# A change to a kernel

A Trainium2 kernel in raw Bass. Each change is traced through the code before it is run; then its result is given, and at the end why.

## The inputs

The reference program's inputs, by name, type and shape:

~~~text
x: float32 [12500, 128]
src: int32 [200000]
dst: int32 [200000]
edge_attr_9: float32 [200000, 9]
edge_weight: float32 [200000]
L0_gnn_Wq1: float32 [128, 128]
L0_gnn_bq1: float32 [128]
L0_gnn_Wk1: float32 [128, 128]
L0_gnn_bk1: float32 [128]
L0_gnn_Wv1: float32 [128, 128]
L0_gnn_bv1: float32 [128]
L0_gnn_We1: float32 [1, 128]
L0_gnn_Ws1: float32 [128, 128]
L0_gnn_bs1: float32 [128]
L0_gnn_Wq2: float32 [128, 128]
L0_gnn_bq2: float32 [128]
L0_gnn_Wk2: float32 [128, 128]
L0_gnn_bk2: float32 [128]
L0_gnn_Wv2: float32 [128, 128]
L0_gnn_bv2: float32 [128]
L0_gnn_We2: float32 [1, 128]
L0_gnn_Ws2: float32 [128, 128]
L0_gnn_bs2: float32 [128]
L1_gnn_w0: float32 [32, 1, 32]
L1_gnn_w1: float32 [32, 1, 32]
L1_gnn_w2: float32 [32, 1, 32]
L1_gnn_w3: float32 [32, 1, 32]
L1_gnn_w4: float32 [32, 1, 32]
~~~

## The kernel

This version passes the check below. Parts that the changes do not touch are left out, as marked.

~~~python
from contextlib import ExitStack
from math import factorial
import numpy as np
import concourse.bass as bass
from concourse import mybir
ALU = mybir.AluOpType
ACT = mybir.ActivationFunctionType
AX = mybir.AxisListType
F32 = mybir.dt.float32
BF16 = mybir.dt.bfloat16
I32 = mybir.dt.int32
P = 128
D = 128
H = 4
# ... lines 15 to 21 stand in the diff
MW = 352
NCOEF = 13
BIG = 1e38
KEY = 1e33
EPS = 1e-5
SCALE = float(1.0 / np.sqrt(np.float32(CH)))
CLAMPED = "the block numbers are clamped to 0 .. blocks - 1 where they are made"
def ceil_div(a, b):
    return (a + b - 1) // b
def sizes(n_nodes, n_edges):
    nb = ceil_div(n_nodes, P)
    nt = ceil_div(n_edges, C * P)
    groups = ceil_div(nt + nb - 1, NCH)
    groups += groups % 2
    return nb + nb % 2, nt, groups, ceil_div(groups * NCH, P)
def blocks_per_batch(nbe):
    return max(k for k in range(1, 8) if nbe % (2 * k) == 0 and nbe // k >= 6)
def wigner_112():
    def ratio(a, b):
        return float(a) / float(b)
    def coeff(j1, m1, j2, m2, j3, m3):
        vmin = int(max(-j1 + j2 + m3, -j1 + m1, 0))
        vmax = int(min(j2 + j3 + m1, j3 - j1 + j2, j3 + m3))
        f = lambda n: factorial(round(n))
        c = ((2.0 * j3 + 1.0) * ratio(f(j3 + j1 - j2) * f(j3 - j1 + j2) * f(j1 + j2 - j3) * f(j3 + m3) * f(j3 - m3),
                                         f(j1 + j2 + j3 + 1) * f(j1 - m1) * f(j1 + m1) * f(j2 - m2) * f(j2 + m2))) ** 0.5
        s = 0
        for v in range(vmin, vmax + 1):
            s += (-1) ** (v + j2 + m2) * ratio(f(j2 + j3 + m1 - v) * f(j1 - m1 + v),
                                                  f(v) * f(j3 - j1 + j2 - v) * f(j3 + m3 - v) * f(v + j1 - j2 - m3))
        return float(c * s)
    def basis(l):
        q = np.zeros((2 * l + 1, 2 * l + 1), dtype=np.complex128)
        for m in range(-l, 0):
            q[l + m, l + abs(m)] = 1 / np.sqrt(2)
            q[l + m, l - abs(m)] = -1j / np.sqrt(2)
        q[l, l] = 1
        for m in range(1, l + 1):
            q[l + m, l + abs(m)] = (-1) ** m / np.sqrt(2)
            q[l + m, l - abs(m)] = 1j * (-1) ** m / np.sqrt(2)
# ... lines 62 to 69 left out
def build(nc, x_p, src_t, dst_t, dlast, ew_t, attr_t, weights, out):
    n_rows = x_p.shape[0]
    n_nodes = weights["n_nodes"]
    n_edges = weights["n_edges"]
    NBE, NT, G, NBLK = sizes(n_nodes, n_edges)
# ... lines 75 to 77 left out
        return nc.dram_tensor(name, shape, dt, kind="Internal").ap()
# ... lines 79 to 87 left out
    with ExitStack() as top:
        def sem(name):
            return top.enter_context(nc.semaphore(name))
# ... lines 91 to 94 left out
        step_tables(nc, sem, locals())
        att = attention_sems(sem)
        with ExitStack() as mid:
# ... lines 98 to 101 left out
            node_phase(nc, sem, env, 0)
            attention_pass(nc, env, 0)
            node_phase(nc, sem, env, 1)
            attention_pass(nc, env, 1)
            node_phase(nc, sem, env, 2)
        with ExitStack() as mid:
            mtab = mid.enter_context(nc.sbuf_tensor("mtab", [P, NBE * MW], F32))
            env = dict(locals())
            message_pass(nc, sem, env)
            final_phase(nc, sem, env)
def step_tables(nc, sem, env):
# ... lines 113 to 121 left out
    with ExitStack() as c:
# ... lines 123 to 155 left out
        consts = sem("pre_consts"); consts0 = sem("pre_consts0"); dl_in = sem("pre_last"); cd = sem("pre_calc")
        bt = sem("pre_bt"); br = sem("pre_br"); bout = sem("pre_bout")
        gat = [sem(f"pre_gather{q}") for q in range(2)]
        rf = sem("pre_rowsf"); tr = sem("pre_tr"); ev = sem("pre_ev")
        atc = sem("pre_attr"); coz = sem("pre_coef"); tw = sem("pre_two")
        st = [sem(f"pre_store{q}") for q in range(2)]
# ... lines 162 to 165 left out
        def _(pool):
# ... lines 167 to 174 left out
            for k in range(NBLK):
                if k >= 2:
                    pool.wait_ge(tr, C * (k - 1))
# ... lines 178 to 198 left out
        def _(pe):
# ... lines 200 to 204 left out
            for k in range(NBLK):
                q = k % 2
                pe.wait_ge(rf, 3 * (k + 1))
                for r in range(C):
# ... lines 209 to 220 left out
                    last.then_inc(tr, 1)
        @block.scalar
        def _(act):
            for n in range(NBLK * C):
                k, r = n // C, n % C
                act.wait_ge(tr, n + 1)
# ... lines 227 to 233 left out
        def _(dve):
# ... lines 235 to 263 left out
            for k in range(NBLK):
                q = k % 2
                dve.wait_ge(gat[q], 64 * (k // 2 + 1))
                if k:
                    dve.wait_ge(tr, C * k)
# ... lines 269 to 275 left out
                for r in range(C):
                    dve.wait_ge(tr, C * k + r + 1)
# ... lines 278 to 299 left out
def node_phase(nc, sem, env, kind):
# ... lines 301 to 303 left out
    W = env["weights"]
# ... lines 305 to 307 left out
    with ExitStack() as c:
        def sb(nm, shape, dt=F32):
            return c.enter_context(nc.sbuf_tensor(name + nm, shape, dt))
        we_o = sb("we_o", [P, D]) if kind else None
        if kind < 2:
            we_q = sb("we_q", [P, D])
            wqe = sb("wqe", [P, D + H])
            bqe = sb("bqe", [P, D + H])
            w3 = sb("w3", [P, 3 * D])
            b3 = sb("b3", [P, 3 * D])
            wt = sb("wt", [P, 2, D])
            hT = sb("hT", [P, 2, D])
            kvs = sb("kvs", [P, 2, KB, 3 * D])
            pT = c.enter_context(nc.psum_tensor(name + "pT", [P, 2, 512], F32))
            pq = c.enter_context(nc.psum_tensor(name + "pq", [P, 2, 512], F32))
            pk = c.enter_context(nc.psum_tensor(name + "pk", [P, 2, 512], F32))
        if kind != 1:
            xin = sb("xin", [P, 2, KB, D])
            stat = sb("stat", [P, 2, KB, 6])
            mv = sb("mv", [P, 2, KB, 2])
            sd = sb("sd", [P, 2, KB])
            rs = sb("rs", [P, 2, KB])
            nb = sb("nb", [P, 2, KB])
        if kind:
            sin = sb("sin", [P, 2, KB, D])
            den = sb("den", [P, KB, H])
            rec = sb("rec", [P, KB, H])
            pwr = sb("pwr", [P, KB, H])
            t1 = sb("t1", [P, KB, D])
            t2 = sb("t2", [P, KB, D])
            t3 = sb("t3", [P, KB, D])
# ... lines 339 to 349 stand in the diff
        k_aggr = min(max(1, (KB - 1) // 3), KB - 1)
        k_norm = min(k_aggr + 3, KB - 1)
        loads = {0: 1, 1: 1, 2: 2}[kind]
        block = c.enter_context(nc.Block())
        def rows(ap, m, q):
            return ap[bass.ds((2 * m + q) * (KB * P), KB * P), :].rearrange("(k p) n -> p k n", p=P)
        def done(m, q, k):
            return (2 * m + q) * KB + (k + 1)
        def following(m, q):
            return (m, 1) if q == 0 else (m + 1, 0)
        def whole(eng, batch):
            batch(0, 0, 0, False)
            batch(0, 1, 1, False)
            with eng.Fori(1, HB - 1) as m:
                batch(m, 0, 2, False)
                batch(m, 1, 2, False)
            batch(HB - 1, 0, 2, False)
            batch(HB - 1, 1, 2, True)
        @block.sync
        def _(sp):
            if kind < 2:
                l = kind + 1
                def row(ap):
                    return ap.rearrange("(a n) -> a n", a=1).partition_broadcast(P)
                sp.dma_start(wqe[:, 0:D], W[f"Wq{l}"]).then_inc(wl, 16)
                sp.dma_start(bqe[:, 0:D], row(W[f"bq{l}"])).then_inc(wl, 16)
                for i, k in enumerate("kvs"):
                    sp.dma_start(w3[:, i * D:(i + 1) * D], W[f"W{k}{l}"]).then_inc(wl, 16)
                    sp.dma_start(b3[:, i * D:(i + 1) * D], row(W[f"b{k}{l}"])).then_inc(wl, 16)
                sp.dma_start(we_q[:, :], W[f"We{l}"].partition_broadcast(P)).then_inc(wl, 16)
            if kind > 0:
                sp.dma_start(we_o[:, :], W[f"We{kind}"].partition_broadcast(P)).then_inc(wl, 16)
            def batch(m, q, n, last):
                if n == 2:
                    sp.wait_ge(hr, done(m - 1, q, KB - 1))
                    sp.nop(nofuse=True)
                if kind != 1:
                    sp.dma_start(xin[:, q, :, :], rows(env["x_p"], m, q)).then_inc(xl[q], 16)
                if kind > 0:
                    sp.dma_start(sin[:, q, :, :], rows(env["skip_d"][kind - 1], m, q)).then_inc(xl[q], 16)
            whole(sp, batch)
        @block.gpsimd
        def _(pool):
            def batch(m, q, n, last):
                if kind < 2:
                    pool.wait_ge(kd, done(m, q, KB - 1))
                    pool.nop(nofuse=True)
                    pool.dma_start(rows(env["kv_d"][kind], m, q), kvs[:, q, :, 0:2 * D]).then_inc(st[q], 16)
                    pool.dma_start(rows(env["skip_d"][kind], m, q), kvs[:, q, :, 2 * D:3 * D]).then_inc(st[q], 16)
                else:
                    pool.wait_ge(hr, done(m, q, KB - 1))
# ... lines 401 to 407 left out
        def _(pe):
            if kind == 2:
                return
            def turn(m, q, k, first):
                i = (q * KB + k) % 2
                pe.wait_ge(hr, done(m, q, k))
                if not first:
                    pe.wait_ge(hs, done(m, q, k - 2))
                pe.transpose(pT[:, i, 0:D], h[:, q, k, :], ident[:, :]).then_inc(tt, 1)
            def project(m, q, k, first):
                i = (q * KB + k) % 2
                pe.wait_ge(hs, done(m, q, k))
                if not first:
                    pe.wait_ge(qd, done(m, q, k - 2))
                pe.matmul(pk[:, i, 0:3 * D], hT[:, i, :], w3[:, :], start=True, stop=True)
                pe.matmul(pq[:, i, 0:D + H], hT[:, i, :], wqe[:, :], start=True, stop=True).then_inc(mm, 1)
            def batch(m, q, n, last):
                for k in range(KB):
                    if k + 1 < KB:
                        turn(m, q, k + 1, n == 0 and k == 0)
                    elif not last:
                        turn(*following(m, q), 0, n == 0 and KB == 1)
                    project(m, q, k, n * KB + k < 2)
            pe.wait_ge(wx, 4)
            turn(0, 0, 0, True)
            whole(pe, batch)
        def deviations(act, m, q):
            act.wait_ge(ch, (2 * m + q) * per + (N_ROWS + N_STAT))
            act.activation(sd[:, q, :], mv[:, q, :, 1], ACT.Sqrt, bias=eps[:, 0:1]).then_inc(sq, 1)
        def normalise(act, m, q, n):
            act.wait_ge(ch, (2 * m + q) * per + per)
            if kind == 0 and n == 2:
                act.wait_ge(tt, done(m - 1, q, KB - 1))
            if kind == 2 and n == 2:
                act.wait_ge(st[q], m * 32)
            for k in range(KB):
                s, b = rs[:, q, k:k + 1], nb[:, q, k:k + 1]
                if kind == 0:
                    act.activation(h[:, q, k, :], xin[:, q, k, :], ACT.Relu, scale=s, bias=b).then_inc(hr, 1)
                else:
                    act.activation(h[:, q, k, 0:MUL], x1[:, q, k, 0:MUL], ACT.Relu, scale=s, bias=b)
                    act.activation(h[:, q, k, MUL:D].rearrange("p (i u) -> p i u", i=3),
                                   x1[:, q, k, MUL:D].rearrange("p (u i) -> p i u", i=3), ACT.Relu,
# ... lines 451 to 457 stand in the diff
                    normalise(act, m, q, n)
                    return
                for k in range(KB):
                    if kind == 0 and k == k_norm and not last:
                        deviations(act, *following(m, q))
                    i = (q * KB + k) % 2
                    act.wait_ge(tt, done(m, q, k))
                    if n * KB + k >= 2:
                        act.wait_ge(mm, done(m, q, k - 2))
                    act.activation(hT[:, i, :], pT[:, i, 0:D], ACT.Copy).then_inc(hs, 1)
                if kind == 0 and not last:
                    normalise(act, *following(m, q), min(n + 1, 2))
            if kind == 0:
                deviations(act, 0, 0)
                normalise(act, 0, 0, 0)
# ... lines 473 to 479 stand in the diff
                dve.tensor_tensor(wt[:, 1, :], bqe[:, 0:D], we_q[:, :], ALU.mult).then_inc(wx, 1)
                dve.wait_ge(wx, 2)
                dve.tensor_reduce(wqe[:, D:D + H], wt[:, 0, :].rearrange("p (h c) -> p h c", h=H), AX.X, ALU.add).then_inc(wx, 1)
                dve.tensor_reduce(bqe[:, D:D + H], wt[:, 1, :].rearrange("p (h c) -> p h c", h=H), AX.X, ALU.add).then_inc(wx, 1)
                dve.wait_ge(wx, 4)
            def heads(ap):
                return ap.rearrange("p k (h c) -> p k h c", h=H)
            def steps(m, q, n):
                def after(k):
                    dve.wait_ge(ch, (2 * m + q) * per + k)
                def tab(col, w):
                    return otab[:, bass.ds((2 * m + q) * (KB * OW), KB * OW)].rearrange("p (k w) -> p k w", w=OW)[:, :, col:col + w]
                def denominators():
                    dve.wait_ge(xl[q], (m + 1) * (16 * loads))
                    if n:
                        after(0)
                    dve.tensor_scalar(den[:, :, :], tab(D, H), 1e-30, None, ALU.max).then_inc(ch, 1)
                def reciprocals():
                    after(1)
                    dve.reciprocal(rec[:, :, :], den[:, :, :]).then_inc(ch, 1)
                def weight_sums():
                    after(2)
                    dve.tensor_tensor(pwr[:, :, :], tab(D + H, H), rec[:, :, :], ALU.mult).then_inc(ch, 1)
                def v_part():
                    r4 = rec[:, :, :].unsqueeze(3).to_broadcast((P, KB, H, CH))
                    dve.tensor_tensor(heads(t1[:, :, :]), heads(tab(0, D)), r4, ALU.mult).then_inc(ch, 1)
                def e_part():
                    after(3)
# ... lines 508 to 510 left out
                def both():
                    after(5)
                    if kind == 1 and n:
                        dve.wait_ge(hr, (2 * m + q) * KB)
                    dve.tensor_tensor(t3[:, :, :], t1[:, :, :], t2[:, :, :], ALU.add).then_inc(ch, 1)
                def with_skip():
                    after(6)
                    if kind == 1:
                        if n == 2:
                            dve.wait_ge(tt, done(m - 1, q, KB - 1))
                        dve.tensor_tensor(h[:, q, :, :], t3[:, :, :], sin[:, q, :, :], ALU.add).then_inc(hr, KB)
# ... lines 522 to 528 left out
                def stats():
                    if kind == 0:
                        dve.wait_ge(xl[q], (m + 1) * (16 * loads))
# ... lines 532 to 543 left out
                def inverse():
                    dve.wait_ge(sq, 2 * m + (q + 1))
# ... lines 546 to 556 left out
            def evacuate(m, q, k, n):
                i = (q * KB + k) % 2
                dve.wait_ge(mm, done(m, q, k))
                if k == 0 and n == 2:
                    dve.wait_ge(st[q], m * 32)
                dve.tensor_tensor(kvs[:, q, k, :], pk[:, i, 0:3 * D], b3[:, :], ALU.add).then_inc(kd, 1)
                dve.tensor_tensor(qtab[:, bass.ds(((2 * m + q) * KB + k) * QW, D + H)], pq[:, i, 0:D + H], bqe[:, :],
                                  ALU.add).then_inc(qd, 1)
# ... lines 565 to 567 left out
                        step()
                    return
                ahead = [] if last else steps(*following(m, q), min(n + 1, 2))
                for k in range(KB):
                    for place, step in ahead:
                        if place == k:
                            step()
                    evacuate(m, q, k, n)
            if kind < 2:
                for _, step in steps(0, 0, 0):
                    step()
            whole(dve, batch)
            if kind < 2:
                dve.memset(otab[:, :], 0.0)
def attention_sems(sem):
    names = ("oh", "ohT", "ohTc", "qmm", "prod", "qwe", "red", "al1", "alpha", "d4", "aT", "dTs", "pen", "scan1",
             "rowsT", "rw", "rowv", "cr", "fe", "fac", "cols", "cin", "scan2", "mx", "mT", "da", "p", "pp", "pw",
             "ohf", "vp", "vals", "agg", "oadd", "facps", "facn", "resc", "init")
    s = {k: sem("a_" + k) for k in names}
    for k in ("idx", "dl", "bA", "w", "bB"):
        s["ld_" + k] = [sem(f"a_ld_{k}{q}") for q in range(2)]
    s["kv"] = [[sem(f"a_kv{q}_{c}") for c in range(NCH)] for q in range(2)]
    return s
def attention_pass(nc, env, L):
    G, SP = env["G"], env["SP"]
    ident, ident_b, iota_b = env["ident"], env["ident_b"], env["iota_b"]
    qtab, otab = env["qtab"], env["otab"]
    S = env["att"]
    kv_d = env["kv_d"][L]
# ... lines 597 to 603 stand in the diff
        def psum(nm, shape, dt=F32):
            return c.enter_context(nc.psum_tensor(name + nm, shape, dt))
        kv = sb("kv", [P, 2 * T, 2 * D])
        idx = sb("idx", [P, 2 * T], I32)
        dl = sb("dl", [P, 2, T])
        wq = sb("wq", [P, 2, T])
        bA = sb("bA", [1, 2 * NCH], I32)
        bB = sb("bB", [1, 2 * NCH], I32)
        oh = sb("oh", [P, 2 * T, P], BF16)
        ohT = sb("ohT", [P, 2, C, P])
        ohf = sb("ohf", [P, 2, C, P])
        vals = sb("vals", [P, 2, C, OW])
        prod = sb("prod", [P, C, D])
        alpha = sb("alpha", [P, 2, H, T])
        qw = sb("qw", [P, 2, H, T])
        tmp = sb("tmp", [P, H, T])
        d4 = sb("d4", [P, H, T])
        pp = sb("pp", [P, 2, T, 2 * H])
        dTs = sb("dTs", [R4, P])
        pen = sb("pen", [R4, P + 1])
        f1 = sb("f1", [R4, P])
        b1 = sb("b1", [R4, P])
        cin = sb("cin", [R4, 2])
        mx = sb("mx", [R4, P])
        rw = sb("rw", [1, 4, H, T])
        fx = sb("fx", [1, H, T + 1])
        lx = sb("lx", [1, H, T + 1])
        dlx = sb("dlx", [1, T + 1])
        pc = sb("pc", [1, T])
# ... lines 633 to 678 left out
        def summed(m, q, ch, g):
            if ch >= LAG:
                return (*prev(m, q), ch - LAG) if 1 <= g <= G else None
            return (*prev(m, q, 2), ch - LAG + NCH) if 2 <= g <= G + 1 else None
# ... lines 683 to 740 left out
                gathers(m, 1, False)
        @block.tensor
        def _(pe):
            def turn_onehot(m, q, ch):
                pe.wait_ge(S["oh"], done(m, q, NCH, ch + 1))
                for r in range(C):
                    last = pe.transpose(ohT_ps[:, r * P:(r + 1) * P], oh[:, q * T + ch * C + r, :], ident_b[:, :])
                last.then_inc(S["ohT"], 1)
            def q_rows(m, q, ch):
                if ch == 0:
                    pe.wait_ge(S["ld_bA"][q], nth(m, 16))
                    pe.nop(nofuse=True)
                col = nc.values_load(bA[0:1, q * NCH + ch:q * NCH + ch + 1], engines=(mybir.EngineType.PE,), min_val=0,
                                     max_val=(env["NBE"] - 1) * QW, skip_runtime_bounds_check_because=CLAMPED)
                pe.wait_ge(S["ohTc"], done(m, q, NCH, ch + 1))
                for r in range(C):
                    last = pe.matmul(q_ps[:, ch % 2, r * QW:r * QW + D + H], ohT[:, ch % 2, r, :],
                                     qtab[:, bass.ds(col, D + H)], start=True, stop=True)
                last.then_inc(S["qmm"], 1)
            def sums(m, q, ch):
                pe.wait_ge(S["vp"], done(m, q, NCH, ch + 1))
                pe.wait_ge(S["vals"], done(m, q, NCH, ch + 1))
                for r in range(C):
                    last = pe.matmul(agg[:, ch % 2, 0:OW], ohf[:, ch % 2, r, :], vals[:, ch % 2, r, :],
                                     start=(r == 0), stop=(r == C - 1))
                last.then_inc(S["agg"], 1)
            def turn(m, q, g):
                hm, hq = prev(m, q)
                chain = 1 <= g <= G
# ... lines 770 to 795 stand in the diff
                    if g < G and ahead(m, q, ch, 2, g):
                        turn_onehot(*ahead(m, q, ch, 2, g))
                    if summed(m, q, ch, g):
                        sums(*summed(m, q, ch, g))
            turn_onehot(0, 0, 0)
            pe.wait_ge(S["ohTc"], done(0, 0, NCH, 1))
            turn_onehot(0, 0, 1)
            q_rows(0, 0, 0)
            turns(pe, turn)
        @block.scalar
        def _(act):
            def copy_ohT(m, q, ch):
                act.wait_ge(S["ohT"], done(m, q, NCH, ch + 1))
                if not early(m, q, ch):
                    cm, cq = (m, q) if ch >= 2 else prev(m, q)
                    act.wait_ge(S["qmm"], done(cm, cq, NCH, (ch - 2) % NCH + 1))
                act.activation(ohT[:, ch % 2, :, :].rearrange("p r n -> p (r n)"), ohT_ps[:, 0:C * P],
                               ACT.Copy).then_inc(S["ohTc"], 1)
            def onehots_32(m, q, u):
                if not early(m, q, u):
                    cm, cq = (m, q) if u >= 2 else prev(m, q)
                    act.wait_ge(S["agg"], done(cm, cq, NCH, (u - 2) % NCH + 1))
                act.activation(ohf[:, u % 2, :, :], oh[:, q * T + u * C:q * T + (u + 1) * C, :],
                               ACT.Copy).then_inc(S["ohf"], 1)
            def weights_in(m, q, u):
                if u == 0:
                    act.wait_ge(S["pw"], done(m, q, 1, 1))
                act.activation(vals[:, u % 2, :, D:OW], pp[:, q, u * C:(u + 1) * C, :], ACT.Copy).then_inc(S["vp"], 1)
            def turn(m, q, g):
                hm, hq = prev(m, q)
                chain = 1 <= g <= G
                for ch in range(NCH):
                    if g < G:
                        if ch == 0 and g >= 2:
                            pm, pq = prev(m, q, 2)
                            act.wait_ge(S["alpha"], done(pm, pq, 1, 1))
                        act.wait_ge(S["prod"], done(m, q, NCH, ch + 1))
# ... lines 833 to 846 stand in the diff
                        act.activation(fe[0:1, :], dm[0:1, :], ACT.Exp, scale=SCALE).then_inc(S["fe"], 1)
                    if chain and ch == LAG:
                        weights_in(hm, hq, 0)
                    nxt = summed(m, q, ch + 1, g) if ch + 1 < NCH else \
                        summed(*((m, 1) if q == 0 else (m + 1, 0)), 0, g + 1)
                    if nxt:
                        onehots_32(*nxt)
                        if nxt[2]:
# ... lines 855 to 861 stand in the diff
                                       scale=SCALE).then_inc(S["pp"], 1)
            copy_ohT(0, 0, 0)
            copy_ohT(0, 0, 1)
            turns(act, turn)
        @block.vector
        def _(dve):
            def onehots(m, q, ch):
                if ch == 0:
                    dve.wait_ge(S["ld_dl"][q], nth(m, 16))
                if not (isinstance(m, int) and m == 0):
                    pm, pq = prev(m, q, 2)
                    dve.wait_ge(S["ohf"], done(pm, pq, NCH, ch + 1))
                for r in range(C):
                    s = ch * C + r
                    last = dve.tensor_scalar(oh[:, q * T + s, :], iota_b[:, :], dl[:, q, s:s + 1], None, ALU.is_equal)
                last.then_inc(S["oh"], 1)
            def products(m, q, ch):
                if not (isinstance(m, int) and m == 0 and q == 0 and ch == 0):
                    cm, cq = (m, q) if ch else prev(m, q)
                    dve.wait_ge(S["red"], done(cm, cq, NCH, (ch - 1) % NCH + 1))
                dve.wait_ge(S["kv"][q][ch], nth(m, 16 * C))
                dve.wait_ge(S["qmm"], done(m, q, NCH, ch + 1))
                s = q * T + ch * C
                dve.tensor_tensor(prod[:, :, :], kv[:, s:s + C, 0:D],
                                  q_ps[:, ch % 2, 0:C * QW].rearrange("p (r w) -> p r w", w=QW)[:, :, 0:D],
                                  ALU.mult).then_inc(S["prod"], 1)
            def reduces(m, q, ch):
                dve.wait_ge(S["prod"], done(m, q, NCH, ch + 1))
                dve.tensor_reduce(alpha[:, q, :, ch * C:(ch + 1) * C].rearrange("p h r -> p r h"),
# ... lines 891 to 922 left out
            def row_keys(m, q):
                dve.wait_ge(S["dTs"], done(m, q, 1, 1))
                dve.tensor_tensor(pen[:, 1:P], dTs[:, 0:P - 1], dTs[:, 1:P], ALU.subtract).then_inc(S["pen"], 1)
            def row_scans(m, q):
# ... lines 927 to 967 left out
            def full_scans(m, q):
                dve.wait_ge(S["cin"], done(m, q, 1, 1))
                dve.tensor_tensor_scan(f1[:, :], pen[:, 0:P], aT_ps, cin[:, 0:1], ALU.add, ALU.max).then_inc(S["scan2"], 1)
                dve.tensor_tensor_scan(b1[:, ::-1], pen[:, P:0:-1], aT_ps[:, ::-1], cin[:, 1:2], ALU.add,
                                       ALU.max).then_inc(S["scan2"], 1)
            def maxima(m, q):
                dve.wait_ge(S["scan2"], done(m, q, 2, 2))
                dve.tensor_tensor(mx[:, :], f1[:, :], b1[:, :], ALU.max).then_inc(S["mx"], 1)
                dve.wait_ge(S["fe"], done(m, q, 1, 1))
                dve.tensor_scalar(fac[0:1, :], fe[0:1, :], -1.0, None, ALU.add).then_inc(S["fac"], 1)
            def below_max(m, q):
                dve.wait_ge(S["mT"], done(m, q, 1, 1))
                dve.tensor_tensor(tmp[:, :, :].rearrange("p h t -> p (h t)"), alpha[:, q, :, :].rearrange("p h t -> p (h t)"),
                                  mT_ps, ALU.subtract).then_inc(S["da"], 1)
            def times_weight(m, q):
                dve.wait_ge(S["ld_bB"][q], nth(m, 16))
                dve.wait_ge(S["pp"], done(m, q, 1, 1))
                wb = wq[:, q, :].unsqueeze(2).to_broadcast((P, T, H))
                dve.tensor_tensor(pp[:, q, :, H:2 * H], pp[:, q, :, 0:H], wb, ALU.mult).then_inc(S["pw"], 1)
            def factor(m, q):
                dve.wait_ge(S["facps"], done(m, q, 1, 1))
                dve.tensor_scalar(facn[:, :], fac_ps, 1.0, None, ALU.add).then_inc(S["facn"], 1)
            def rescale(m, q, col):
                dve.wait_ge(S["facn"], done(m, q, 1, 1))
                if before(m, q, 0):
                    pm, pq, _ = before(m, q, 0)
                    dve.wait_ge(S["oadd"], done(pm, pq, NCH, NCH))
                ov = otab[:, bass.ds(col, D)].rearrange("p (h c) -> p h c", h=H)
# ... lines 996 to 1004 stand in the diff
                    if 1 <= g <= G:
                        for piece in places.get((ch, place), ()):
                            if isinstance(piece, int):
                                carries(hm, hq, piece)
                            else:
                                piece(hm, hq)
                for ch in range(NCH):
                    now = summed(m, q, ch, g)
                    was = before(*now) if now else None
                    if g < G:
                        products(m, q, ch)
                    chain(ch, 1)
                    if was:
                        col = block_column(*was)
                    if now and now[2] == 0:
                        col0 = block_column(*now)
                    if g < G and ahead(m, q, ch, 2, g):
                        onehots(*ahead(m, q, ch, 2, g))
                    chain(ch, 2)
                    if now:
                        weighted(*now)
                    chain(ch, 3)
                    if g < G:
                        reduces(m, q, ch)
                    chain(ch, 4)
                    if was:
                        add_sums(*was, col)
                    chain(ch, 5)
# ... lines 1033 to 1049 left out
def message_pass(nc, sem, env):
    G, NBE = env["G"], env["NBE"]
    iota_b = env["iota_b"]
    mtab = env["mtab"]
    with ExitStack() as c:
# ... lines 1055 to 1070 left out
        ld = [sem(f"m_ld{q}") for q in range(2)]
        li = [sem(f"m_li{q}") for q in range(2)]
        hs = env["att"]["kv"]
        earlier = 2 * (G // 2) * 16 * C
        cs = sem("m_coef"); sq = sem("m_apart"); a0 = sem("m_a0"); a1 = sem("m_a1"); pr = sem("m_prod")
        p01 = sem("m_first_two"); rd = sem("m_vec"); ag = sem("m_agg_s"); ad = sem("m_add"); z = sem("m_zero")
# ... lines 1077 to 1110 left out
        def _(pool):
            def group(m, q, n):
                for ch in range(NCH):
                    if n == 2:
                        pm, pq = prev(m, q, 2)
                        pool.wait_ge(rd, done(pm, pq, NCH, ch + 1))
                        pool.wait_ge(a0, done(pm, pq, NCH, ch + 1))
                    if ch == 0:
                        pool.wait_ge(li[q], m * 16 + 16)
                    pool.nop(nofuse=True)
                    for r in range(C):
                        s = q * T + ch * C + r
                        pool.indirect_dma_start(
                            out=hv[:, s, :], out_offset=None, in_=env["h_d"],
                            in_offset=bass.IndirectOffsetOnAxis(ap=idx[:, s:s + 1], axis=0)).then_inc(hs[q][ch], 16)
            whole(pool, group)
        @block.scalar
        def _(act):
            act.wait_ge(z, 1)
            def group(m, q, n):
                act.wait_ge(ld[q], m * 48 + 48)
                if n == 2:
                    pm, pq = prev(m, q, 2)
                    act.wait_ge(rd, done(pm, pq, NCH, NCH))
                act.activation(co_ps[:, q, 0:T * NCOEF], co[:, q, :, :].rearrange("p t k -> p (t k)"),
                               ACT.Copy).then_inc(cs, 1)
                for ch in range(NCH):
                    if n or ch >= 2:
                        act.wait_ge(ag, done(*back(m, q, ch)[:2], NCH, back(m, q, ch)[2]))
                    for r in range(C):
                        s = ch * C + r
                        last = act.activation(apart[:, ch % 2, r, :], iota_b[:, :], ACT.Square, scale=-1.0, bias=dl[:, q, s:s + 1])
                    last.then_inc(sq, 1)
                    act.wait_ge(hs[q][ch], m * 48 + (48 + earlier))
                    for r in range(C):
                        s = ch * C + r
                        act.activation(vals[:, ch % 2, r, 0:D], hv[:, q * T + s, :], ACT.Copy, scale=co[:, q, s, 12:13])
                    act.wait_ge(sq, done(m, q, NCH, ch + 1))
                    act.activation(oh[:, ch % 2, :, :], apart[:, ch % 2, :, :], ACT.Relu, scale=-1.0, bias=one[:, 0:1]).then_inc(a0, 1)
            whole(act, group)
        @block.tensor
        def _(pe):
            pe.wait_ge(z, 1)
            def group(m, q, n):
                for ch in range(NCH):
                    pe.wait_ge(a0, done(m, q, NCH, ch + 1))
                    pe.wait_ge(rd, done(m, q, NCH, ch + 1))
                    if n or ch >= 2:
                        bm, bq, bc = back(m, q, ch)
                        pe.wait_ge(ad, done(bm, bq, NCH, bc))
                    for r in range(C):
                        last = pe.matmul(agg[:, ch % 2, 0:MW], oh[:, ch % 2, r, :], vals[:, ch % 2, r, :],
                                         start=(r == 0), stop=(r == C - 1))
                    last.then_inc(ag, 1)
            whole(pe, group)
        @block.vector
        def _(dve):
            dve.memset(one[:, :], 1.0)
            dve.memset(mtab[:, :], 0.0).then_inc(z, 1)
            dve.wait_ge(z, 1)
            def block_column(m, q, ch):
                return nc.values_load(bB[0:1, q * NCH + ch:q * NCH + ch + 1], engines=(mybir.EngineType.DVE,), min_val=0,
                                      max_val=(NBE - 1) * MW, skip_runtime_bounds_check_because=CLAMPED)
            def add_sums(m, q, ch, col):
                dve.wait_ge(ag, done(m, q, NCH, ch + 1))
                if not (isinstance(m, int) and m == 0 and q == 0 and ch == 0):
                    dve.wait_ge(ad, done(m, q, NCH, ch))
                mb = mtab[:, bass.ds(col, MW)]
                dve.tensor_tensor(mb, agg[:, ch % 2, 0:MW], mb, ALU.add).then_inc(ad, 1)
            def group(m, q, n):
                dve.wait_ge(ld[q], m * 48 + 48)
                dve.wait_ge(cs, done(m, q, 1, 1))
                for ch in range(NCH):
                    if n or ch >= 2:
                        bm, bq, bc = back(m, q, ch)
                        dve.wait_ge(ag, done(bm, bq, NCH, bc))
                    dve.wait_ge(hs[q][ch], m * 48 + (48 + earlier))
                    s0 = ch * C
                    here = slice(q * T + s0, q * T + s0 + C)
                    if n or ch:
                        dve.wait_ge(rd, done(m, q, NCH, ch))
                    for i in range(3):
                        p = prod0[:, :, :, :] if i == 0 else \
                            prod12[:, i - 1, 0:C * D].rearrange("p (r k u) -> p r k u", r=C, k=4)
                        dve.tensor_tensor(p, hv[:, here, MUL + i * MUL:MUL + (i + 1) * MUL].unsqueeze(2)
                                          .to_broadcast((P, C, 4, MUL)),
                                          cp[:, q, s0:s0 + C, i:12:3].unsqueeze(3).to_broadcast((P, C, 4, MUL)),
                                          ALU.mult).then_inc(pr, 1)
                    dve.tensor_tensor(vals[:, ch % 2, :, D:D + 96].rearrange("p r (k u) -> p r k u", k=3),
                                      hv[:, here, 0:MUL].unsqueeze(2).to_broadcast((P, C, 3, MUL)),
                                      cp[:, q, s0:s0 + C, 9:12].unsqueeze(3).to_broadcast((P, C, 3, MUL)),
                                      ALU.mult).then_inc(a1, 1)
                    before = (bm, bq, bc - 1) if n or ch >= 2 else None
                    if before:
                        col = block_column(*before)
                    out = vals[:, ch % 2, :, D + 96:MW]
                    flat = lambda i: prod12[:, i, 0:C * D].rearrange("p (r w) -> p r w", r=C)
                    dve.wait_ge(pr, done(m, q, 3 * NCH, 3 * ch + 3))
                    dve.tensor_tensor(out, prod0[:, :, :, :].rearrange("p r k u -> p r (k u)"), flat(0), ALU.add).then_inc(p01, 1)
                    if before:
                        add_sums(*before, col)
                    dve.wait_ge(p01, done(m, q, NCH, ch + 1))
                    dve.tensor_tensor(out, out, flat(1), ALU.add).then_inc(rd, 1)
            whole(dve, group)
            for ch in (NCH - 2, NCH - 1):
                col = block_column(G // 2 - 1, 1, ch)
                add_sums(G // 2 - 1, 1, ch, col)
def final_phase(nc, sem, env):
    NBE = env["NBE"]
    ident, mtab = env["ident"], env["mtab"]
    W = env["weights"]
    KB = blocks_per_batch(NBE)
    HB = NBE // KB // 2
    r10 = 1.0 / float(np.sqrt(10.0))
    n0 = float(np.sqrt(1.0 / 64)) * r10
    n1 = float(np.sqrt(3.0 / 96)) * r10
    r3 = 1.0 / float(np.sqrt(3.0))
# ... lines 1228 to 1230 left out
    with ExitStack() as c:
# ... lines 1232 to 1241 left out
        wl = sem("f_wl"); wz = sem("f_wz"); wb = sem("f_wb"); xl = [sem(f"f_x{q}") for q in range(2)]
        rn = sem("f_rows"); tt = sem("f_tr"); mc = sem("f_mT"); mm = sem("f_mm"); ys = sem("f_y"); st = [sem(f"f_st{q}") for q in range(2)]
# ... lines 1244 to 1263 left out
        def _(sp):
            for r, k, _, _ in rows:
                sp.dma_start(wraw[r % P:r % P + MUL, r // P, :], W[f"w{k}"]).then_inc(wl, 16)
            def batch(m, q, n):
# ... lines 1268 to 1270 left out
                sp.dma_start(x1[:, q, :, :], dram_rows(env["x1_d"], m, q)).then_inc(xl[q], 16)
# ... lines 1272 to 1282 left out
        def _(pe):
            def turn(m, q, k, first):
# ... lines 1285 to 1290 left out
                last.then_inc(tt, 1)
            def batch(m, q, n):
                for k in range(KB):
# ... lines 1294 to 1302 left out
                    last.then_inc(mm, 1)
# ... lines 1304 to 1307 left out
        def _(act):
            def batch(m, q, n):
                for k in range(KB):
                    i = (q * KB + k) % 2
                    act.wait_ge(tt, done(m, q, k))
                    if n * KB + k >= 2:
                        act.wait_ge(mm, done(m, q, k - 2))
# ... lines 1315 to 1318 left out
        def _(dve):
            dve.memset(wbig[:, :, :], 0.0).then_inc(wz, 1)
            dve.wait_ge(wz, 1)
            dve.wait_ge(wl, 16 * len(rows))
# ... lines 1323 to 1325 left out
            def fetch(m, q, k, first):
                if not first:
                    dve.wait_ge(tt, done(m, q, k - 2))
                dve.tensor_copy(rows_now[:, (q * KB + k) % 2, :],
                                mtab[:, bass.ds(((2 * m + q) * KB + k) * MW, MW)]).then_inc(rn, 1)
            def batch(m, q, n):
                for k in range(KB):
# ... lines 1333 to 1335 left out
                    dve.wait_ge(mm, done(m, q, k))
                    if k == 0:
                        dve.wait_ge(xl[q], m * 16 + 16)
# ... lines 1339 to 1344 left out
def kernel(**inputs):
# ... lines 1346 to 1378 left out
    aps = {n: nc.dram_tensor(n, a.shape, _mybir.dt.from_np(a.dtype), kind="ExternalInput").ap() for n, a in arrays.items()}
    out = nc.dram_tensor("out", (NBE * P, D), F32, kind="ExternalOutput").ap()
    weights = {short: aps["in_" + short] for short in wnames}
    weights["n_nodes"], weights["n_edges"] = n_nodes, n_edges
    build(nc, aps["x_p"], aps["src_t"], aps["dst_t"], aps["dlast"], aps["ew_t"], aps["attr_t"], weights, out)
    r = _run(nc, [arrays], core_ids=[0])
    return r.results[0]["out"][:n_nodes]
~~~

## The check

Each version is built for the chip and then run in the instruction-level simulator with its race detector on. The run must end, and the outputs must be finite and agree with the reference within bounds. A version can fail by a data race, a semaphore race, a deadlock, NaN or inf, wrong values, a read of memory that it has not written, or a refusal by the build. The simulator fills memory that was never written with NaN and refuses most reads of bytes that still belong to an earlier tile.

## Change 1, to the kernel above

~~~diff
--- before.py
+++ after.py
@@ -15,7 +15,7 @@
 CH = D // H
 MUL = 32
 T = 24
-C = 3
+C = 2
 NCH = T // C
 QW = 136
 OW = 136
@@ -339,11 +339,14 @@
         h = sb("h", [P, 2, KB, D])
         x1 = sb("x1", [P, 2, KB, D]) if kind == 2 else None
         eps = sb("eps", [P, 1])
-        wl = sem(name + "weights"); wx = sem(name + "wx"); xl = [sem(name + f"x{q}") for q in range(2)]
-        ch = sem(name + "dve"); sq = sem(name + "sqrt"); hr = sem(name + "h"); tt = sem(name + "tr")
-        hs = sem(name + "hT"); mm = sem(name + "proj"); kd = sem(name + "kvs"); qd = sem(name + "q")
+        wl = sem(name + "weights"); xl = [sem(name + f"x{q}") for q in range(2)]
+        ch = sem(name + "dve"); hr = sem(name + "h")
         st = [sem(name + f"st{q}") for q in range(2)]
-        ez = sem(name + "eps")
+        if kind != 1:
+            sq = sem(name + "sqrt"); ez = sem(name + "eps")
+        if kind < 2:
+            wx = sem(name + "wx"); tt = sem(name + "tr"); hs = sem(name + "hT"); mm = sem(name + "proj")
+            kd = sem(name + "kvs"); qd = sem(name + "q")
         N_ROWS = {0: 0, 1: 6, 2: 8}[kind]
         N_STAT = 2 if kind != 1 else 0
         per = N_ROWS + (N_STAT + 2 if kind != 1 else 0)
@@ -451,7 +454,8 @@
                                    scale=s, bias=b).then_inc(hr, 1)
         @block.scalar
         def _(act):
-            act.wait_ge(ez, 1)
+            if kind != 1:
+                act.wait_ge(ez, 1)
             def batch(m, q, n, last):
                 if kind == 2:
                     deviations(act, m, q)
@@ -473,7 +477,8 @@
             whole(act, batch)
         @block.vector
         def _(dve):
-            dve.memset(eps[:, :], EPS).then_inc(ez, 1)
+            if kind != 1:
+                dve.memset(eps[:, :], EPS).then_inc(ez, 1)
             dve.wait_ge(wl, 16 * {0: 9, 1: 10, 2: 1}[kind])
             if kind < 2:
                 dve.tensor_tensor(wt[:, 0, :], wqe[:, 0:D], we_q[:, :], ALU.mult).then_inc(wx, 1)
@@ -597,7 +602,7 @@
     name = f"e{L}_"
     R4 = H * T
     NR = 9
-    LAG = 5
+    TURN, ROWS, COLS, BACK, LAG = 0, 2, 5, 6, 7
     with ExitStack() as c:
         def sb(nm, shape, dt=F32):
             return c.enter_context(nc.sbuf_tensor(name + nm, shape, dt))
@@ -770,26 +775,26 @@
                 for ch in range(NCH):
                     if g < G and ahead(m, q, ch, 1, g):
                         q_rows(*ahead(m, q, ch, 1, g))
-                    if chain and ch == 0:
+                    if chain and ch == TURN:
                         pe.wait_ge(S["alpha"], done(hm, hq, 1, 1))
                         pe.wait_ge(S["d4"], done(hm, hq, 1, 1))
                         pe.transpose(aT_ps, alpha[:, hq, :, :].rearrange("p h t -> p (h t)"), ident[:, :])
                         pe.transpose(dT_ps, d4[:, :, :].rearrange("p h t -> p (h t)"), ident[:, :]).then_inc(S["aT"], 1)
-                    if chain and ch == 1:
+                    if chain and ch == ROWS:
                         pe.wait_ge(S["scan1"], done(hm, hq, 2, 2))
                         for j, col in enumerate((f1[:, P - 1:P], b1[:, 0:1], dTs[:, 0:1], dTs[:, P - 1:P])):
                             last = pe.transpose(row_ps[0:1, j * R4:(j + 1) * R4], col, ident[0:R4, 0:R4])
                         last.then_inc(S["rowsT"], 1)
-                    if chain and ch == 3:
+                    if chain and ch == COLS:
                         pe.wait_ge(S["cr"], done(hm, hq, 2, 2))
                         for j in range(2):
                             last = pe.matmul(col_ps[:, j:j + 1], cr[0:1, j, :, :].rearrange("p h t -> p (h t)"), one[0:1, 0:1],
                                              start=True, stop=True)
                         last.then_inc(S["cols"], 1)
-                    if chain and ch == 4:
+                    if chain and ch == BACK:
                         pe.wait_ge(S["mx"], done(hm, hq, 1, 1))
                         pe.transpose(mT_ps, mx[:, :], ident[0:R4, 0:R4]).then_inc(S["mT"], 1)
-                    if chain and ch == 5:
+                    if chain and ch == LAG:
                         pe.wait_ge(S["ohf"], done(hm, hq, NCH, 1))
                         pe.wait_ge(S["fac"], done(hm, hq, 1, 1))
                         pe.matmul(fac_ps, ohf[0:1, 0, 0, :], fac[0:1, :], start=True, stop=True).then_inc(S["facps"], 1)
@@ -833,14 +838,14 @@
                         act.activation(qw[:, q, :, ch * C:(ch + 1) * C].rearrange("p h r -> p r h"),
                                        q_ps[:, ch % 2, 0:C * QW].rearrange("p (r w) -> p r w", w=QW)[:, :, D:D + H],
                                        ACT.Copy).then_inc(S["qwe"], 1)
-                    if chain and ch == 0:
+                    if chain and ch == TURN:
                         act.wait_ge(S["aT"], done(hm, hq, 1, 1))
                         act.activation(dTs[:, :], dT_ps, ACT.Copy, scale=KEY).then_inc(S["dTs"], 1)
-                    if chain and ch == 1:
+                    if chain and ch == ROWS:
                         act.wait_ge(S["rowsT"], done(hm, hq, 1, 1))
                         act.activation(rw[0:1, :, :, :].rearrange("p k h t -> p (k h t)"), row_ps[0:1, 0:4 * R4],
                                        ACT.Copy).then_inc(S["rw"], 1)
-                    if chain and ch == 3:
+                    if chain and ch == COLS:
                         act.wait_ge(S["cols"], done(hm, hq, 1, 1))
                         act.activation(cin[:, :], col_ps, ACT.Copy).then_inc(S["cin"], 1)
                         act.wait_ge(S["rowv"], done(hm, hq, NR, 8))
@@ -855,7 +860,7 @@
                             weights_in(*nxt)
                     if g < G and ahead(m, q, ch, 2, g):
                         copy_ohT(*ahead(m, q, ch, 2, g))
-                    if chain and ch == 4:
+                    if chain and ch == BACK:
                         act.wait_ge(S["da"], done(hm, hq, 1, 1))
                         act.activation(p2, tmp[:, :, :], ACT.Exp, scale=SCALE).then_inc(S["p"], 1)
                         act.activation(pp[:, hq, :, 0:H].rearrange("p t h -> p h t"), tmp[:, :, :], ACT.Exp,
@@ -996,9 +1001,10 @@
                 op = otab[:, bass.ds(col + D, 2 * H)].rearrange("p (k h) -> p k h", h=H)
                 dve.tensor_tensor(ov, ov, facn[:, :].unsqueeze(2).to_broadcast((P, H, CH)), ALU.mult).then_inc(S["resc"], 1)
                 dve.tensor_tensor(op, op, facn[:, :].unsqueeze(1).to_broadcast((P, 2, H)), ALU.mult).then_inc(S["resc"], 1)
-            places = {(0, 4): (row_keys,), (0, 5): (row_scans,), (1, 4): (1,), (1, 5): (2,), (2, 1): (3,), (2, 2): (4,),
-                      (2, 3): (5, 6), (2, 4): (7,), (2, 5): (8,), (3, 1): (9,), (3, 4): (full_scans,), (3, 5): (maxima,),
-                      (4, 4): (below_max,), (5, 1): (times_weight,), (5, 4): (factor,)}
+            places = {(TURN + 1, 1): (row_keys,), (TURN + 1, 3): (row_scans,), (ROWS + 1, 1): (1,), (ROWS + 1, 3): (2,),
+                      (ROWS + 1, 5): (3,), (ROWS + 2, 1): (4,), (ROWS + 2, 3): (5, 6), (ROWS + 2, 4): (7,), (ROWS + 2, 5): (8,),
+                      (COLS, 1): (9,), (COLS, 5): (full_scans,), (BACK, 1): (maxima,), (BACK, 4): (below_max,),
+                      (LAG, 1): (times_weight,), (LAG, 4): (factor,)}
             def turn(m, q, g):
                 hm, hq = prev(m, q)
                 def chain(ch, place):
~~~

### Trace

1. Hunks, in order.
- `C = 3` to `C = 2`: `NCH = T // C` goes from 8 to 12. This touches `sizes`, the shapes of `ohT`, `ohf`, `vals`, `prod`, `bA`, `bB`, the semaphores `S["kv"][q][c]`, every count written with `C` or `NCH`, `step_tables` and `message_pass`.
- `node_phase` semaphores: `sq`, `ez` exist only for `kind != 1`; `wx`, `tt`, `hs`, `mm`, `kd`, `qd` only for `kind < 2`.
- ScalarE: the wait on `ez` is skipped for kind 1.
- VectorE: the memset of `eps` and its increment of `ez` are skipped for kind 1.
- `LAG = 5` becomes `TURN, ROWS, COLS, BACK, LAG = 0, 2, 5, 6, 7`; `summed` uses `LAG`.
- TensorE: chain steps move from ch 0, 1, 3, 4, 5 to 0, 2, 5, 6, 7.
- ScalarE: copies move to ch 0, 2, 5.
- ScalarE: the two `Exp` move to ch 6.
- VectorE: `places` is re-laid.

2. Literals that depend on `C`. In `message_pass` the gathers increment `hs[q][ch]` once per `r in range(C)`:
`pool.indirect_dma_start(out=hv[:, s, :], ...).then_inc(hs[q][ch], 16)`.
Each visit of (m, q, ch) adds 16·C: 48 before the change, 32 after it. The consumers wait with a literal:
`act.wait_ge(hs[q][ch], m * 48 + (48 + earlier))` and `dve.wait_ge(hs[q][ch], m * 48 + (48 + earlier))`.
The 48 equals 16·3, the old increment per visit. `earlier = 2 * (G // 2) * 16 * C` follows `C`, and matches two attention passes whose consumer waits on `nth(m, 16 * C)`. `hs = env["att"]["kv"]` therefore stands at `earlier` when the pass begins.

3. Does the wait at m = 0 get met? For q = 0, ch = 0 the wait needs `earlier + 48`.
- Group (0, 0) on GpSimd issues two gathers on `hs[0][0]`: `earlier + 32`.
- Group (0, 1) increments only `hs[1][*]`.
- The next increments of `hs[0][0]` come in group (1, 0). That is the third group, so `n == 2`, and the gather is preceded by `pool.wait_ge(rd, done(pm, pq, NCH, ch + 1))` and the same wait on `a0`, with `(pm, pq) = prev(1, 0, 2) = (0, 0)`. Both need a value of 1 at ch = 0.
- `rd` is incremented by the last `dve.tensor_tensor(out, out, flat(1), ALU.add)` of chunk 0, which follows VectorE's wait on `hs[0][0]` in program order.
- `a0` is incremented by the `Relu` into `oh`, which follows ScalarE's wait on `hs[0][0]`.
So VectorE and ScalarE wait for `earlier + 48`, the semaphore rests at `earlier + 32`, and GpSimd waits on `rd` and `a0`. TensorE waits on `a0` as well. This is a closed cycle. The local `whole`, `prev` and `done` of `message_pass` are left out.

4. Does the finding depend on those unseen helpers? Total increments on `hs[q][ch]` in this pass are (G/2)·32. The last trip, m = G/2 − 1, waits for `earlier + 48·(G/2)`. Since 48·(G/2) exceeds 32·(G/2) for every G, the last wait cannot be met even if GpSimd ran freely. The hang holds on every schedule.

5. Can the wait be met by a partial count? At `earlier + 32` nothing further is in flight on that semaphore, so no value of 48 is ever reached. No read of `hv` occurs, and no semaphore or data race precedes the hang at this place.

6. The other literals. `ld[q]` waits for `m * 48 + 48`; its increments are left out, and it is waited once per group, outside the `ch` loop. In `step_tables`, `dve.wait_ge(gat[q], 64 * (k // 2 + 1))` and `pe.wait_ge(rf, 3 * (k + 1))` are literals. 64 is four DMAs, which is not 16·C for C = 3, though it equals 16·(C + 1); 3 equals the old `C`. The incrementing lines are left out. A mismatch in `rf` with fewer increments would also stop an engine for ever.

7. Semaphore count. The Trainium skill, "Trainium Kernel Development and Optimization", gives 256 hardware semaphores per NeuronCore. `S["kv"]` grows from 2·8 = 16 to 2·12 = 24, plus 8. The node phases drop `sq`, `ez` for kind 1 and six names for kind 2, minus 8. The total is unchanged, so this raises no build refusal.

8. Dropped names in `node_phase`. For kind 2, TensorE has `if kind == 2: return`; ScalarE returns after `normalise`, whose `tt` wait is under `kind == 0`; GpSimd uses `kd` under `kind < 2`; `wx` on VectorE sits under `if kind < 2`; `with_skip` uses `tt` under `kind == 1`; VectorE's batch returns before `evacuate`. For kind 1, `deviations`, the only printed reader of `eps` and writer of `sq`, is called under `kind == 0` or `kind == 2`. `inverse` waits on `sq`, and the list that selects it is left out; `N_STAT = 2 if kind != 1 else 0` shows no statistics steps for kind 1. The removed `ez` wait ordered only the `eps` memset.

9. Attention chain, by position (ch, place).
- `aT`: TensorE ch 0; `dTs`: ScalarE ch 0; `row_keys` (1, 1) waits `dTs`; `row_scans` (1, 3).
- TensorE ch 2 waits `scan1`; ScalarE ch 2 gives `rw`; carries 1 to 8 run at (3, 1) to (4, 5), carry 9 at (5, 1).
- TensorE ch 5 waits `cr`. VectorE reaches (5, 1) after `products(5)`, which needs `qmm` for chunk 5; `q_rows` runs one ahead, at TensorE ch 4. No cycle.
- `full_scans` (5, 5) waits `cin` from ScalarE ch 5, which needs `prod` 5 and `cols`: both earlier.
- `maxima` (6, 1) follows `products(6)`, whose `q_rows` is issued at the head of TensorE ch 5. TensorE ch 6 issues `q_rows(7)`, needing `ohTc` from ScalarE ch 5, then waits `mx`. `below_max` (6, 4) waits `mT`.
- ScalarE ch 6: `summed(ch 7)` gives chunk 0, so `onehots_32` runs and `weights_in` is skipped; then it waits `da`. `times_weight` (7, 1) waits `pp`; TensorE ch 7 waits `ohf` and `fac`; `factor` (7, 4) waits `facps`.
Every printed wait has its increment at an earlier position.

10. `summed` with LAG = 7, NCH = 12: ch 7..11 give chunks 0..4 of the previous group; ch 0..6 give chunks 5..11 of the group two back. `onehots` of chunk u for the same `q` waits `ohf` of that group at `ch + 1`. `onehots` ahead by 2 at ch 3 writes chunk 5, copied by `onehots_32` at the end of the previous turn. At ch 4 it writes chunk 6, copied at ScalarE ch 0. The copies lead the overwrites. The gather and load waits of lines 683 to 740 are left out.

11. Shapes. `C * QW` falls from 408 to 272 fp32 and `C * P` from 384 to 256, both inside a bank; the other `C`-sized tiles shrink. `bA`, `bB` grow by 32 bytes each.

12. Weighing. The printed attention schedule and the semaphore pruning show no fault. The `hs` waits in `message_pass` keep 48 while the gathers now add 32, and steps 3 and 4 show the wait is unreachable on every schedule. An earlier fault in the unprinted parts of `step_tables` is possible but not shown. The forecast is a deadlock at the first chunk of `message_pass`.

Verdict before the run: it deadlocks (chance of passing: 2 in 100).

### Result

The version deadlocked.

~~~text
DeadlockException: Deadlock detected!
simulate(): machine quiescent with 23 timeline(s) still parked — deadlock:
  core 0 I-13585: parked on SemWait { wait: SyncWait { sync_type: semaphore, id: 233, ant_name: Some("m_a1"), wait_mode: sem_ge_reg, wait_value: None, wait_reg: Some("SP_tmp_13582") }, receive_overhead_ns: 0 }
  core 0 I-13836: parked on SemWait { wait: SyncWait { sync_type: semaphore, id: 236, ant_name: Some("m_vec"), wait_mode: sem_ge_reg, wait_value: None, wait_reg: Some("Pool_tmp_13833") }, receive_overhead_ns: 8 }
  core 0 I-14117: parked on SemWait { wait: SyncWait { sync_type: semaphore, id: 165, ant_name: Some("a_kv0_0"), wait_mode: sem_ge_imm, wait_value: Some(2416), wait_reg: None }, receive_overhead_ns: 8 }
[cut]
~~~

## Trying a fix

Steps 2 to 4 found this. The `a_kv0_0` wait for 2416 is `earlier + 48` with `earlier` 2368 (G of 74 or 75); two gathers reach 2400. Pool is parked on `m_vec`, SP on `m_a1`; the message is cut. Both `hs` waits need `16 * C`.

~~~diff
--- before.py
+++ after.py
@@ -1148,5 +1148,5 @@
                         last = act.activation(apart[:, ch % 2, r, :], iota_b[:, :], ACT.Square, scale=-1.0, bias=dl[:, q, s:s + 1])
                     last.then_inc(sq, 1)
-                    act.wait_ge(hs[q][ch], m * 48 + (48 + earlier))
+                    act.wait_ge(hs[q][ch], m * (16 * C) + (16 * C + earlier))
                     for r in range(C):
                         s = ch * C + r
@@ -1191,5 +1191,5 @@
                         bm, bq, bc = back(m, q, ch)
                         dve.wait_ge(ag, done(bm, bq, NCH, bc))
-                    dve.wait_ge(hs[q][ch], m * 48 + (48 + earlier))
+                    dve.wait_ge(hs[q][ch], m * (16 * C) + (16 * C + earlier))
                     s0 = ch * C
                     here = slice(q * T + s0, q * T + s0 + C)
~~~

Each visit now adds 32 and both consumers wait for exactly that sum, so every gather of the visit is counted and none of the next. The run had already passed `step_tables` and attention, so their literals 64 and 3 did not hang it. The `ld[q]` count of 48 stands outside the chunk loop and is left. The remaining risk is a literal or race in left-out lines of `message_pass`, or wrong values that the hang hid. Chance of passing: 90 in 100.

The patched version passed the check.

The run confirms that the two `hs` waits were the fault and that no other printed or left-out line fails the check at `C = 2`; the patched version was not run on a chip. This is a cure: each wait counts exactly the gathers of its visit, no order is added and nothing of the change is given up. Of "G of 74 or 75" only 74 is possible, because `groups += groups % 2` makes G even. Neither hunk was tested alone.

## Why change 1 failed

A wait for all the gathers of a visit has to ask for what the issuing loop has added by the end of that visit, no more and no less: here `earlier` plus 16·C for each visit so far. The count comes from `.then_inc(hs[q][ch], 16)` inside `for r in range(C)`. Before the change the literal was right only because 16·3 = 48. A chip would hang too (not run): the Trainium skill, "Debugging Trainium Hangs", names unsatisfiable semaphore waits as a cause of hangs.

The trace in hindsight. Steps 2 to 4 decided it, and they hold: the message shows GpSimd held as step 3 has it. Step 3 rested on the left-out `whole`, `prev` and `done`; step 4 removed the dependence on `prev` and `done`, and still takes from `whole` that GpSimd and the two consumers visit the same groups.

Steps 6, 8, 9 and 10 rested partly on left-out lines. The patched version changes only the two `hs` waits, so `m * 48 + 48` on `ld[q]`, `64 * (k // 2 + 1)` on `gat[q]` and `3 * (k + 1)` on `rf` are met at `C = 2`, and the pruned semaphores and re-laid chain pass in the simulator.

To carry over. When a constant such as `C` that sets the number of DMAs per chunk changes, search every phase for literal wait values and recompute each against its incrementing loop at 16 per DMA, including phases that the diff leaves alone but that reuse the same semaphores.
